# A change to a kernel

A Trainium2 kernel in raw Bass. Each change is traced through the code before it is run; then its result is given, and at the end why.

## The inputs

The reference program's inputs, by name, type and shape:

~~~text
x: float32 [2, 2048, 512]
ctx_768: float32 [2, 128, 384]
g_xattn: float32 [2]
g_ffn: float32 [2]
L0_xattn_Wq: float32 [512, 512]
L0_xattn_bq: float32 [512]
L0_xattn_Wkv: float32 [1024, 384]
L0_xattn_bkv: float32 [1024]
L0_xattn_Wo: float32 [512, 512]
L0_xattn_bo: float32 [512]
L0_ffn_w_router: float32 [512]
L0_ffn_W_qkv: float32 [1536, 512]
L0_ffn_W_out: float32 [512, 512]
L0_ffn_g1: float32 [512]
L0_ffn_g2: float32 [512]
L0_ffn_W1: float32 [1365, 512]
L0_ffn_W2: float32 [1365, 512]
L0_ffn_W3: float32 [512, 1365]
L1_xattn_Wq: float32 [512, 1024]
L1_xattn_Wk: float32 [384, 1024]
L1_xattn_Wv: float32 [384, 1024]
L1_xattn_Wo: float32 [1024, 512]
L1_xattn_bo: float32 [512]
L1_ffn_w1: float32 [2048, 512]
L1_ffn_conv_w: float32 [2048, 1, 3]
L1_ffn_conv_b: float32 [2048]
L1_ffn_w2: float32 [512, 2048]
~~~

## The kernel

This version passes the check below. Parts that the changes do not touch are left out, as marked.

~~~python
from contextlib import ExitStack, contextmanager
import numpy as np
import concourse.bass as bass
from concourse import mybir
ALU = mybir.AluOpType
ACT = mybir.ActivationFunctionType
AX = mybir.AxisListType
F32 = mybir.dt.float32
F32R = mybir.dt.float32r
BF16 = mybir.dt.bfloat16
I8 = mybir.dt.int8
I32 = mybir.dt.int32
P = 128
NB = 2
S = 2048
D = 512
KD = D // P
CTX = 128
DC = 384
KC = DC // P
H = 16
TILE = 512
# ... lines 23 to 25 left out
HG = 4
GROUPS = H // HG
CAP = 256
HALVES = CAP // P
SEL = NB * CAP
# ... lines 31 to 42 left out
    def sem(name):
        handles.append(nc.alloc_semaphore(name=prefix + name))
        return handles[-1]
# ... lines 46 to 71 left out
def constants(nc, ctx, io):
    c = {}
    def sb(name, shape, dt):
        c[name] = ctx.enter_context(nc.sbuf_tensor(name, shape, dt))
        return c[name]
    ident, identb = sb("ident", [P, P], F32), sb("identb", [P, P], BF16)
    ones = sb("ones", [P, P], F32)
    pick = sb("pick", [P, HG, P], BF16)
    half = sb("minus_half", [P, SUB], F32)
    graw, gates = sb("gates_raw", [P, 4], F32), sb("gates", [P, 4], F32)
    made, loaded = ctx.enter_context(nc.semaphore("const_made")), ctx.enter_context(nc.semaphore("gates_loaded"))
    tanhs = ctx.enter_context(nc.semaphore("gates_tanh"))
    with nc.Block() as block:
        @block.sync
        def _(sp):
            for n, name in enumerate(("g_xattn", "g_ffn")):
                sp.dma_start(graw[:, 2 * n:2 * n + 2],
                             io[name].rearrange("(a n) -> a n", a=1).to_broadcast([P, 2])).then_inc(loaded, 16)
        @block.gpsimd
        def _(pool):
            pool.memset(ident[:, :], 0.0).then_inc(made, 1)
            pool.memset(identb[:, :], 0.0).then_inc(made, 1)
            pool.memset(ones[:, :], 1.0).then_inc(made, 1)
            pool.memset(half[:, :], -0.5).then_inc(made, 1)
            pool.memset(pick[:, :, :], -1.0).then_inc(made, 1)
            pool.wait_ge(made, 5)
            for m in (ident, identb):
                pool.affine_select(out=m[:, :], in_=m[:, :], compare_op=ALU.not_equal, fill=1.0, base=0,
                                   pattern=[[-1, P]], channel_multiplier=1).then_inc(made, 1)
            pool.affine_select(out=pick[:, :, :], in_=pick[:, :, :], compare_op=ALU.is_ge, fill=0.0, base=0,
                               pattern=[[-P // HG, HG], [0, P]], channel_multiplier=1).then_inc(made, 1)
            pool.wait_ge(made, 8)
            pool.affine_select(out=pick[:, :, :], in_=pick[:, :, :], compare_op=ALU.is_ge, fill=0.0, base=1,
                               pattern=[[P // HG, HG], [0, P]], channel_multiplier=-1).then_inc(made, 1)
        @block.scalar
        def _(act):
            act.wait_ge(loaded, 32)
            act.activation(gates[:, :], graw[:, :], ACT.Tanh).then_inc(tanhs, 1)
# ... lines 110 to 117 stand in the diff
        sb = lambda n, s: ctx.enter_context(nc.sbuf_tensor(L["name"] + n, s, F32))
        inner, MT = L["inner"], L["inner"] // P
        self.io, self.L, self.ps = io, L, ps
        self.kh, self.kl, self.V = kept_tensors
        self.cT, self.wk, self.wv = sb("ctxT", [P, KC, NB * CTX]), sb("wk", [P, KC, inner]), sb("wv", [P, KC, inner])
# ... lines 123 to 135 stand in the diff
        sp.dma_start(self.cT[:, :, :], rows(io["ctxT"])).then_inc(self.loaded, 16)
        sp.dma_start(self.wk[:, :, :], rows(io[L["wk"]])).then_inc(self.loaded, 16)
        sp.dma_start(self.wv[:, :, :], rows(io[L["wv"]])).then_inc(self.loaded, 16)
        if L["bias"]:
            sp.dma_start(self.bk[:, :], io["bk0"]).then_inc(self.loaded, 16)
            sp.dma_start(self.bv[:, :], io["bv0"].rearrange("(a n) -> a n", a=1).to_broadcast([P, L["inner"]]))\
              .then_inc(self.loaded, 16)
    def multiply(self, pe):
        pe.wait_ge(self.loaded, 16 * self.n_loads)
        for n in range(self.MT + self.NV):
            if n >= 4:
                need(pe, self.kept_k, min(n - 3, self.MT))
                need(pe, self.kept_v, n - 3 - self.MT)
            for k in range(KC):
                if n < self.MT:
                    mm = pe.matmul(self.ps[:, n % 4, 0:NB * CTX], self.wk[:, k, n * P:(n + 1) * P],
                                   self.cT[:, k, :], start=k == 0, stop=k == KC - 1)
                else:
                    b, h = divmod(n - self.MT, self.NV // NB)
                    mm = pe.matmul(self.ps[:, n % 4, :], self.cT[:, k, b * CTX:(b + 1) * CTX],
                                   self.wv[:, k, h * TILE:(h + 1) * TILE], start=k == 0, stop=k == KC - 1)
            mm.then_inc(self.made, 1)
    def keep_k(self, act, tiles=None):
        for n in range(self.MT) if tiles is None else tiles:
            act.wait_ge(self.made, n + 1)
            src = self.ps[:, n % 4, 0:NB * CTX].rearrange("p (b c) -> p b c", b=NB)
            if self.L["bias"]:
                act.activation(self.kT[:, n, :, :], src, ACT.Identity, bias=self.bk[:, n:n + 1]).then_inc(self.kept_k, 1)
            else:
# ... lines 165 to 174 stand in the diff
            dve.wait_ge(self.made, self.MT + n + 1)
            cols = slice(h * TILE, (h + 1) * TILE)
            dve.tensor_tensor(self.V[:, b, cols], self.ps[:, (self.MT + n) % 4, :], self.bv[:, cols], ALU.add)\
               .then_inc(self.kept_v, 1)
    def keep_v(self, act, parts=None):
        for n in range(self.NV) if parts is None else parts:
            b, h = divmod(n, self.NV // NB)
# ... lines 182 to 197 stand in the diff
    QG = QT // GROUPS
    HT = P // dh
    name = L["name"]
    scale = float(dh) ** -0.5
# ... lines 202 to 208 stand in the diff
        X = sb("x", [P, SUB, D])
        R = [sb(f"res{i}", [P, SUB, D]) for i in range(2)]
        xt = [sb(f"xT{i}", [P, KD, P]) for i in range(2)]
        xh, xl = sb("xT_high", [P, KD, TILE], F32R), sb("xT_low", [P, KD, TILE], F32R)
        qh, ql = sb("q_high", [P, QT, TILE], F32R), sb("q_low", [P, QT, TILE], F32R)
        oT = [sb(f"oT{i}", [P, QT, TILE]) for i in range(2)]
        wq = oT[1][:, :, :].rearrange("p q n -> p (q n)").rearrange("p (k n) -> p k n", k=KD)
        pr = sb("probs", [P, HG, TILE])
# ... lines 217 to 219 left out
        mx = sb("mx", [P, SUB, HG])
        m2 = sb("m2", [P, SUB, P], BF16)
        mT = sb("mT", [P, TILE], BF16)
        post = L["post"]
        if post == "route":
# ... lines 225 to 228 left out
            tgf = cst["gates"][:, 2:3]
        else:
# ... lines 231 to 236 left out
            zeroed, edges = sem("zeroed"), sem("edges")
        st2, mv2 = sb("stats2", [P, SUB, BN]), sb("mv2", [P, SUB, 2])
        var2, rstd2 = sb("var2", [P, SUB]), sb("rstd2", [P, SUB])
        SC = ctx.enter_context(nc.psum_tensor(name + "SC", [P, HG, TILE], F32))
        PJ = ctx.enter_context(nc.psum_tensor(name + "PJ", [P, TILE], F32))
        stage = None if context else ContextStage(nc, ctx, sem, io, L, (kh, kl, V), SC)
# ... lines 243 to 246 left out
        mps = SC[:, HG - 1, 0:TILE // 2].bitcast(BF16)
# ... lines 248 to 254 left out
        x_tr, x_te, x_hi, x_lo = sem("x_transposed"), sem("xT_kept"), sem("xT_high"), sem("xT_low")
        q_mm, q_hi, q_ev = sem("q_made"), sem("q_high"), sem("q_ready")
        m_mm, m_mx, m_hi, m_lo, m_tr, m_te = (sem(n) for n in (
            "m_scores", "m_max", "m_hi", "m_lo", "m_transposed", "mT_ready"))
        s_mm, s_ex = sem("s_made"), sem("probs_ready")
        z_mm, pv, z_r, o_ok = sem("z_made"), sem("pv_made"), sem("rz_ready"), sem("oT_ready")
        w_mm, fin, biased = sem("out_made"), sem("x_added"), sem("res_biased")
        p_st, p_mv, p_var, p_rs, p_xn, p_done = (sem(n) for n in (
            "post_stats", "post_mv", "post_var", "post_rstd", "post_xn", "post_done"))
# ... lines 264 to 271 stand in the diff
        def _(sp):
            rows = lambda x: x.rearrange("(k p) n -> p k n", p=P)
            def load_x(lap, par):
                sp.dma_start(X[:, :, :], x_dr[par, lap]).then_inc(x_in, 16)
            load_x(0, 0)
            sp.dma_start(wq, rows(io[L["wq"]])).then_inc(w_in, 16)
            if L["bias"]:
                sp.dma_start(bq[:, :], io["bq0"]).then_inc(w_in, 16)
            if stage:
                stage.load(sp)
            sp.wait_ge(x_tr, SUB)
            load_x(0, 1)
            sp.dma_start(wo[:, :, :], rows(io[L["wo"]])).then_inc(b_in, 16)
            sp.dma_start(bo[:, :], io[L["bo"]].rearrange("(a n) -> a n", a=1).to_broadcast([P, D])).then_inc(b_in, 16)
# ... lines 286 to 288 left out
            if post == "quantise":
                sp.wait_ge(zeroed, 2)
# ... lines 291 to 315 left out
                if not is_last(lap, par, 3):
                    wait_apart(sp, x_tr, SUB * (n + 3), sp_passed)
                    load_x(lap + 1 + par, par ^ 1)
                if not (isinstance(lap, int) and n == 0):
                    store(lap - 1 + par, par ^ 1)
            run_steps(sp, step, 2)
            store(LAPS - 1, 1)
            for par in range(2):
                sp.wait_ge(stored[par], 48 * (LAPS + 1))
# ... lines 325 to 332 stand in the diff
            def ln_rstd(n):
                pool.wait_ge(ln_var, n + 1)
                pool.tensor_tensor(rstd[:, :], var[:, :], cst["minus_half"][:, :], ALU.pow).then_inc(ln_rs, 1)
            def low_x(n, c):
                pool.wait_ge(x_hi, SUB * n + c + 1)
                pool.tensor_tensor(xl[:, :, c * P:(c + 1) * P], xt[c % 2][:, :, :], xh[:, :, c * P:(c + 1) * P].bitcast(F32),
                                   ALU.subtract).then_inc(x_lo, 1)
            def post_rstd(n, c):
                pool.wait_ge(p_var, SUB * n + c + 1)
                pool.tensor_tensor(rstd2[:, c:c + 1], var2[:, c:c + 1], cst["minus_half"][:, 0:1], ALU.pow)\
# ... lines 343 to 349 left out
            if stage:
                stage.low_k(pool)
# ... lines 352 to 354 left out
            def step(lap, par):
                n = 2 * lap + par
                first = isinstance(lap, int) and n == 0
                for c in range(SUB):
# ... lines 359 to 363 left out
                    if not first:
# ... lines 365 to 377 left out
        def _(act):
            def keep_xT(n, c):
                act.wait_ge(x_tr, SUB * n + c + 1)
                need(act, x_lo, SUB * n + c - 1)
                act.activation(xt[c % 2][:, :, :], TX[:, :, :], ACT.Copy).then_inc(x_te, 1)
                act.wait_ge(x_te, SUB * n + c + 1)
                if c == 0:
                    need(act, q_mm, QT * n)
                act.activation(xh[:, :, c * P:(c + 1) * P], xt[c % 2][:, :, :], ACT.Copy).then_inc(x_hi, 1)
            def keep_mT(k):
                act.wait_ge(m_tr, k + 1)
                act.activation(mT[:, :], mps, ACT.Copy).then_inc(m_te, 1)
            def keep_q(n, m, bank=PJ):
                act.wait_ge(q_mm, QT * n + m + 1)
                if L["bias"]:
                    act.activation(qh[:, m, :], bank[:, :], ACT.Identity, bias=bq[:, m:m + 1]).then_inc(q_hi, 1)
                else:
                    act.activation(qh[:, m, :], bank[:, :], ACT.Copy).then_inc(q_hi, 1)
            for c in range(SUB):
                keep_xT(0, c)
            act.wait_ge(w_in, 32 if L["bias"] else 16)
            for k in range(KD):
                act.activation(wqh[:, k, :], wq[:, k, :], ACT.Copy).then_inc(wq_hi, 1)
            for m in range(QT):
# ... lines 402 to 404 left out
            if stage:
                stage.keep_k(act)
                stage.high_k(act)
            act.wait_ge(b_in, 48 if post == "route" else 32)
            for k in range(QT):
                act.activation(wo[:, k, :], wo[:, k, :], ACT.Copy, scale=tg).then_inc(wo_ok, 1)
            keep_mT(0)
            def step(lap, par):
# ... lines 413 to 420 stand in the diff
                            keep_q(n + 1, QG * j + t)
                    turn_x = j == GROUPS - 1 and not is_last(lap, par, 2)
                    if turn_x:
                        keep_xT(n + 2, 0)
                        keep_xT(n + 2, 1)
                    if j < GROUPS - 1 or not last:
                        keep_mT(GROUPS * n + j + 1)
                    if turn_x:
# ... lines 429 to 432 left out
        def _(pe):
            ident = cst["ident"]
            def transpose_x(n, c):
                pe.wait_ge(ln_x, SUB * n + c + 1)
                need(pe, x_te, SUB * n + c)
                for k in range(KD):
                    mm = pe.transpose(TX[:, k, :], X[:, c, k * P:(k + 1) * P], ident[:, :])
                mm.then_inc(x_tr, 1)
            def project_q(n, par, m, bank=PJ, banks=1):
                pe.wait_ge(x_hi, SUB * (n + 1))
                pe.wait_ge(x_lo, SUB * (n + 1))
                need(pe, q_ev, QT * n + m + 1 - banks)
# ... lines 445 to 449 left out
            def project_out(n, par, c, part, parts):
                if part == 0:
                    pe.wait_ge(o_ok, QT * (n + 1))
                for k in range(part * QT // parts, (part + 1) * QT // parts):
                    mm = pe.matmul(PJ[:, :], oT[par][:, k, c * P:(c + 1) * P], wo[:, k, :],
                                   start=k == 0, stop=k == QT - 1)
                if part == parts - 1:
                    mm.then_inc(w_mm, 1)
            def scores_for_max(n, par, j):
                pe.wait_ge(q_ev, QT * n + QG * (j + 1))
                for t in range(QG):
# ... lines 461 to 473 stand in the diff
                for c in range(SUB):
                    mm = pe.transpose(mps[:, c * P:(c + 1) * P], m2[:, c, :], cst["identb"][:, :])
                mm.then_inc(m_tr, 1)
            def weigh(n, par, j, t):
                if t:
                    pe.wait_ge(o_ok, QT * n + QG * j + t)
                for g in range(HG):
                    v = (HG * j + g) * dh + t * PV
                    mm = pe.matmul(OB[g * PV:(g + 1) * PV, :], V[:, par, v:v + PV], pr[:, g, :],
                                   start=True, stop=True)
                mm.then_inc(pv, 1)
            for c in range(SUB):
                transpose_x(0, c)
            pe.wait_ge(wq_hi, KD)
            pe.wait_ge(wq_lo, KD)
            for m in range(QT):
                project_q(0, 0, m, first_banks[m % 3], 3)
            for c in range(SUB):
                transpose_x(1, c)
# ... lines 493 to 499 stand in the diff
                n = 2 * lap + par
                first = isinstance(lap, int) and n == 0
                last = is_last(lap, par, 1)
                for j in range(GROUPS):
# ... lines 504 to 514 stand in the diff
                    pe.wait_ge(s_ex, H * n + HG * (j + 1))
                    if j < GROUPS - 1:
                        scores_for_max(n, par, j + 1)
                    elif not last:
                        scores_for_max(n + 1, par ^ 1, 0)
                    need(pe, o_ok, QT * n + QG * j)
                    for g in range(HG):
                        mm = pe.matmul(ZB[g * PV:(g + 1) * PV, :], cst["ones"][:, 0:PV], pr[:, g, :],
                                       start=True, stop=True)
                    mm.then_inc(z_mm, 1)
                    if QG > 1 and not last:
                        project_q(n + 1, par ^ 1, QG * j + 1)
# ... lines 527 to 533 left out
                    if more and (QG > 1 or first):
                        turn_maxima(GROUPS * n + j + 1)
                    if not first:
                        if j == 0:
                            pe.wait_ge(wo_ok, QT)
                        if not last:
                            pe.wait_ge(q_ev, QT * (n + 1) + QG * (j + 1))
# ... lines 541 to 543 left out
                        if more and QG == 1:
# ... lines 545 to 547 left out
                    if not first:
# ... lines 549 to 551 left out
                    if QG > 1:
# ... lines 553 to 558 left out
        def _(dve):
            def ln_stats(n, lap, par):
                dve.wait_ge(x_in, 16 * (n + 1))
                for c in range(SUB):
                    dve.bn_stats(stats[:, c, :], X[:, c, :]).then_inc(ln_st, 1)
# ... lines 564 to 568 left out
            def ln_apply(n, par):
                dve.wait_ge(ln_rs, n + 1)
                for c in range(SUB):
                    dve.tensor_scalar(X[:, c, :], X[:, c, :], mv[:, c, 0:1], rstd[:, c:c + 1],
                                      ALU.subtract, ALU.mult).then_inc(ln_x, 1)
# ... lines 574 to 583 left out
            def route(n, lap, par, c):
# ... lines 585 to 588 left out
                dve.tensor_scalar(N2[par][:, c, :], R[par][:, c, :], mv2[:, c, 0:1], rstd2[:, c:c + 1],
                                  ALU.subtract, ALU.mult).then_inc(p_xn, 1)
# ... lines 591 to 595 left out
            def quantise(n, lap, par, c):
# ... lines 597 to 600 left out
                dve.tensor_scalar(xn[:, :], R[par][:, c, :], mv2[:, c, 0:1], rstd2[:, c:c + 1],
                                  ALU.subtract, ALU.mult).then_inc(p_xn, 1)
                dve.wait_ge(p_xn, k)
                dve.tensor_reduce(am[:, c:c + 1], xn[:, :], AX.X, ALU.max, apply_absolute_value=True)\
# ... lines 605 to 615 left out
            def keep_q_low(n, m, bank=PJ):
                dve.wait_ge(q_hi, QT * n + m + 1)
                if L["bias"]:
                    dve.scalar_tensor_tensor(out=ql[:, m, :], in0=bank[:, :], scalar=bq[:, m:m + 1],
                                             in1=qh[:, m, :].bitcast(F32), op0=ALU.add, op1=ALU.subtract)\
                       .then_inc(q_ev, 1)
                else:
                    dve.tensor_tensor(ql[:, m, :], bank[:, :], qh[:, m, :].bitcast(F32), ALU.subtract)\
# ... lines 624 to 626 left out
            for k in range(KD):
                dve.wait_ge(wq_hi, k + 1)
                dve.tensor_tensor(wql[:, k, :], wq[:, k, :], wqh[:, k, :].bitcast(F32), ALU.subtract).then_inc(wq_lo, 1)
            ln_stats(1, 0, 1)
            ln_apply(1, 1)
            dve.wait_ge(m2z, 1)
            for m in range(QT):
                keep_q_low(0, m, first_banks[m % 3])
            if stage:
# ... lines 636 to 644 stand in the diff
                dve.tensor_copy(m[:, :, :, 0], mx[:, :, :]).then_inc(m_hi, 1)
                dve.wait_ge(m_hi, k + 1)
                dve.tensor_tensor(m[:, :, :, 1], mx[:, :, :], m[:, :, :, 0], ALU.subtract).then_inc(m_lo, 1)
            def divide(n, par, j, t):
                dve.wait_ge(pv, QT * n + QG * j + t + 1)
                dve.tensor_tensor(oT[par][:, QG * j + t, :], OB[:, :], rz[:, :], ALU.mult).then_inc(o_ok, 1)
            maxima(0)
            def step(lap, par):
                n = 2 * lap + par
                first = isinstance(lap, int) and n == 0
                ahead, last = not is_last(lap, par, 2), is_last(lap, par, 1)
                for j in range(GROUPS):
                    k = GROUPS * n + j + 1
                    if not last:
                        keep_q_low(n + 1, QG * j)
                    if j < GROUPS - 1 or not last:
                        maxima(k)
                    if QG > 1 and not last:
                        keep_q_low(n + 1, QG * j + 1)
# ... lines 664 to 667 left out
                    if QG == 1 and not first:
                        add_out(n - 1, lap - 1 + par, par ^ 1, j)
                    if not first and j:
# ... lines 671 to 675 left out
                    if QG > 1:
                        divide(n, par, j, 1)
                    if QG > 1 and not first:
                        add_out(n - 1, lap - 1 + par, par ^ 1, j)
                if not first:
# ... lines 681 to 685 left out
LAYER0 = dict(name="A_", dh=32, inner=512, bias=True, gate=0, wk="WkT0", wv="WvT0", wq="WqT0", wo="WoT0", bo="bo0",
              x="x", out="x1_d", post="route")
LAYER1 = dict(name="D_", dh=64, inner=1024, bias=False, gate=1, wk="Wk1", wv="Wv1", wq="Wq1", wo="Wo1", bo="bo1",
              x="x1_d", out="x3_d", post="quantise")
def layout(a):
    a = {k: np.asarray(v) for k, v in a.items()}
    c = np.ascontiguousarray
    kv = a["L0_xattn_Wkv"].reshape(H, 2, 32, DC)
    bkv = a["L0_xattn_bkv"].reshape(H, 2, 32)
    return {
        "x": c(a["x"].reshape(NB * S, D)), "ctxT": c(a["ctx_768"].reshape(NB * CTX, DC).T),
# ... lines 697 to 703 left out
        "Wq1": a["L1_xattn_Wq"], "Wk1": a["L1_xattn_Wk"], "Wv1": a["L1_xattn_Wv"], "Wo1": c(a["L1_xattn_Wo"].reshape(GROUPS, HG, 2, 32, D).transpose(0, 2, 1, 3, 4).reshape(H * 64, D)),
# ... lines 705 to 711 left out
def weight_buffers(nc, ctx, sem, mean):
    sb = lambda n, s, d=F32: ctx.enter_context(nc.sbuf_tensor("W_" + n, s, d))
    return {"raw": [sb(f"raw{i}", [P, WW]) for i in range(2)], "whole": [sb(f"whole{i}", [P, WW], BF16) for i in range(2)],
            "tot": sb("tot", [P, WP]), "sums": sb("sums", [P, 2]), "inv": sb("inv", [P, 2]), "mean": mean,
            "magic": sb("magic", [P, 1]),
            "loaded": [sem(f"w_loaded{i}") for i in range(2)], "stored": [sem(f"w_stored{i}") for i in range(2)],
            **{n: sem("w_" + n) for n in ("summed", "spread", "folded", "means", "inverse", "rounded", "capped",
                                          "ready", "magic_ok")}}
def load_piece(sp, io, wb, i):
# ... lines 721 to 728 left out
    sp.dma_start(w, source).then_inc(wb["loaded"][i % 2], 16)
def measure_piece(act, wb, i):
    act.wait_ge(wb["loaded"][i % 2], 16 * (i // 2 + 1))
# ... lines 732 to 734 left out
def weight_means(dve, wb, spread):
    dve.wait_ge(wb["spread"], 1)
    dve.tensor_reduce(wb["sums"][:, :], spread.rearrange("p (w q) -> p w q", w=2), AX.X, ALU.add)\
# ... lines 738 to 743 left out
def round_piece(act, wb, i):
    act.wait_ge(wb["loaded"][i % 2], 16 * (WH + i // 2 + 1))
    act.activation(wb["raw"][i % 2][:, :], wb["raw"][i % 2][:, :], ACT.Identity, bias=wb["magic"][:, :],
                   scale=wb["inv"][:, i // WH:i // WH + 1]).then_inc(wb["rounded"], 1)
def cap_piece(dve, wb, i):
    raw = wb["raw"][i % 2][:, :]
    dve.wait_ge(wb["rounded"], i + 1)
    dve.tensor_scalar(raw, raw, ROUND, 1.0, ALU.subtract, ALU.min).then_inc(wb["capped"], 1)
# ... lines 752 to 759 left out
def choose_tokens(nc, io, cst, idx, xs, base, prefetch, context):
    NC = S // P
    ON_ACT = 6
    with stage_semaphores(nc, "B_") as sem, ExitStack() as ctx:
        sb = lambda n, s, d=F32: ctx.enter_context(nc.sbuf_tensor("B_" + n, s, d))
# ... lines 765 to 768 left out
        before, places = sb("before", [P, P]), sb("places", [P, CAP])
# ... lines 770 to 774 left out
        loaded, rows, turned, cols = sem("consts"), sem("rows"), sem("turned"), sem("cols")
        zeroed, counted, ranked, hots = sem("zeroed"), sem("counted"), sem("ranked"), sem("hots")
        kps = ctx.enter_context(nc.psum_tensor("B_kps", [P, 4, TILE], F32))
        stage = ContextStage(nc, ctx, sem, io, LAYER1, context, kps)
        negated, relus, signs = sem("negated"), sem("relus"), sem("signs")
        found, conv, ready, got = sem("found"), sem("conv"), sem("idx_ready"), sem("gathered")
        with nc.Block() as block:
            @block.sync
            def _(sp):
                sp.dma_start(s_rc[:, :], io["scores_d"].rearrange("(c p) -> c p", p=P)).then_inc(rows, 16)
                for b in range(NB):
                    sp.dma_start(s_row[:, b, :], io["scores_d"][b * S:(b + 1) * S].rearrange("(a n) -> a n", a=1)
                                 .to_broadcast([P, S])).then_inc(rows, 16)
                sp.dma_start(before[:, :], io["c_before"]).then_inc(loaded, 16)
                sp.dma_start(places[:, :], io["c_places"].to_broadcast([P, CAP])).then_inc(loaded, 16)
                sp.dma_start(tokf[:, :, :], io["c_tok"]).then_inc(loaded, 16)
                stage.load(sp)
                prefetch(sp)
            @block.tensor
            def _(pe):
                pe.wait_ge(rows, 16 * (1 + NB))
                pe.transpose(tps[:, :], s_rc[:, :], cst["ident"][0:NB * NC, 0:NB * NC]).then_inc(turned, 1)
                stage.multiply(pe)
# ... lines 798 to 805 left out
            def _(dve):
                dve.memset(parts[:, :, :], 0.0).then_inc(zeroed, 1)
# ... lines 808 to 810 left out
                dve.wait_ge(loaded, 48)
                dve.tensor_copy(tok[:, :, :], tokf[:, :, :]).then_inc(cols, 1)
                dve.wait_ge(cols, 2)
                dve.wait_ge(zeroed, 1)
                for b in range(NB):
# ... lines 816 to 833 left out
                    dve.tensor_reduce(rank[:, b * NC:(b + 1) * NC], parts[:, b * NC:(b + 1) * NC, :], AX.X, ALU.add)\
# ... lines 835 to 838 left out
                    for c in range(NC):
                        dve.tensor_scalar(hot[:, c, :], places[:, :], rank[:, b * NC + c:b * NC + c + 1], None,
# ... lines 841 to 849 left out
            def _(act):
                def compare(b):
                    for i, c in enumerate(range(NC - ON_ACT, NC)):
                        n = b * NC + c
                        for side, (cols_, scale, bias, sign) in enumerate((
                                (slice(0, c * P), -1.0, s_col, -1.0), (slice(c * P, S), 1.0, s_neg, 1.0))):
# ... lines 856 to 863 left out
                        if done < stage.MT:
                            stage.keep_k(act, [done])
                        elif done < stage.MT + stage.NV:
                            stage.keep_v(act, [done - stage.MT])
                act.wait_ge(zeroed, 1)
# ... lines 869 to 872 left out
                stage.high_k(act)
            @block.gpsimd
            def _(pool):
                stage.low_k(pool)
# ... lines 877 to 882 left out
def choice_layer(nc, io, cst, context, mean):
    NS = NB * HALVES
    HD = D // H
    QT = D // P
    scale = float(HD) ** -0.5
    tgf = cst["gates"][:, 2:3]
    with stage_semaphores(nc, "C_") as sem, ExitStack() as ctx:
        sb = lambda n, s, d=F32: ctx.enter_context(nc.sbuf_tensor("C_" + n, s, d))
# ... lines 891 to 897 left out
        def prefetch(sp):
            rows = lambda x: x.rearrange("(k p) n -> p k n", p=P)
            for n, g in enumerate(("g1", "g2")):
                sp.dma_start(gf[:, n, :], io[g].rearrange("(a n) -> a n", a=1).to_broadcast([P, D])).then_inc(w_in, 16)
            sp.dma_start(maskf[:, :, :], io["c_masks"]).then_inc(w_in, 16)
            sp.dma_start(wqkv[:, :, :], rows(io["WqkvT"])).then_inc(w_in, 16)
            sp.dma_start(wout[:, :, :], rows(io["WoutT"])).then_inc(w_in, 16)
            sp.dma_start(w1[:, :, :], rows(io["W1T"])).then_inc(w_in, 16)
            sp.dma_start(w2[:, :, :], rows(io["W2T"])).then_inc(w_in, 16)
        choose_tokens(nc, io, cst, idx, xs, base, prefetch, context)
# ... lines 908 to 922 left out
        def norm_pool(pool, ve, sc):
            pool.wait_ge(ve, 1)
            pool.tensor_tensor(rs[:, :], ss[:, :], cst["minus_half"][:, 0:NS], ALU.pow).then_inc(sc, 1)
# ... lines 926 to 932 left out
        made, ev, q_low, kz_zero = sem("qkv_made"), sem("qkv_kept"), sem("q_low"), sem("kz_zeroed")
        attn = ctx.enter_context(ExitStack())
        sb2 = lambda n, s, d=F32: attn.enter_context(nc.sbuf_tensor("C_" + n, s, d))
        qh, ql = sb2("q_high", [P, QT, SEL], F32R), sb2("q_low", [P, QT, SEL], F32R)
        kv = sb2("kv", [P, 2 * QT, SEL])
        kT, V = kv[:, 0:QT, :], kv[:, QT:2 * QT, :]
        kzh, kzl = ([sb2(f"kz_{n}{i}", [P, HG, CAP], F32R) for i in range(2)] for n in ("high", "low"))
        with nc.Block() as block:
            @block.vector
            def _(dve):
# ... lines 943 to 950 left out
            def _(pool):
                norm_pool(pool, ve, sc)
                for part in (*kzh, *kzl):
                    pool.memset(part[:, :, :].bitcast(F32), 0.0).then_inc(kz_zero, 1)
            @block.tensor
            def _(pe):
                pe.wait_ge(w_in, 16 * 7)
                transpose_pe(pe, out, turned)
                for n in range(3 * QT):
                    pe.wait_ge(kept, KD)
                    if n >= 8:
                        pe.wait_ge(ev, n - 7)
                        pe.wait_ge(q_low, min(n - 7, QT))
# ... lines 964 to 971 left out
                    mm.then_inc(made, 1)
            @block.scalar
            def _(act):
                for k in range(KD):
                    act.wait_ge(turned, k + 1)
                    act.activation(hT[:, k, :], PS[:, k, :], ACT.Copy).then_inc(kept, 1)
                for n in range(3 * QT):
                    act.wait_ge(made, n + 1)
                    out = qh[:, n, :] if n < QT else kv[:, n - QT, :]
                    act.activation(out, PS[:, n % 8, :], ACT.Copy).then_inc(ev, 1)
        units = [(b, j) for b in range(NB) for j in range(QT)]
        W = CAP + P
        oT = hT
        mx, m2 = sb2("mx", [P, HALVES, HG]), sb2("m2", [P, HALVES, P], BF16)
        mT, pr, rz = sb2("mT", [P, CAP], BF16), sb2("pr", [P, HG, W]), sb2("rz", [P, CAP])
        names = ("kz_high", "kz_low", "m_scores", "m_max", "m_hi", "m_lo", "m_turned", "mT_ready", "s_made", "probs",
                 "pv", "rz", "oT", "m2_zeroed")
        kz_h, kz_l, m_mm, m_mx, m_hi, m_lo, m_tr, m_te, s_mm, s_ex, pv, z_r, o_ok, m2z = (sem("2" + n) for n in names)
# ... lines 990 to 992 left out
        rows = lambda g: slice(g * HD, (g + 1) * HD)
        with nc.Block() as block:
            @block.sync
            def _(sp):
# ... lines 997 to 1001 left out
            def _(pe):
                identb = cst["identb"]
                def scores_for_max(n):
                    b, j = units[n]
                    q, k = qh[:, j, b * CAP:(b + 1) * CAP], kzh[n % 2]
                    pe.wait_ge(kz_h, HG * (n + 1))
# ... lines 1008 to 1019 left out
                for n, (b, j) in enumerate(units):
                    k = (kzh[n % 2], kzl[n % 2])
                    toks = slice(b * CAP, (b + 1) * CAP)
                    late = slice(b * CAP + P, (b + 1) * CAP)
                    pe.wait_ge(m_lo, n + 1)
# ... lines 1025 to 1028 left out
                    pe.wait_ge(kz_l, HG * (n + 1))
                    need(pe, s_ex, HG * n)
                    for g in range(HG):
# ... lines 1032 to 1038 left out
                        pe.matmul(PS[:, g, CAP:W], identb[:, :], lo, start=False, stop=True).then_inc(s_mm, 1)
                    if n + 1 < len(units):
                        scores_for_max(n + 1)
                    pe.wait_ge(s_ex, HG * (n + 1))
# ... lines 1043 to 1051 left out
            def _(act):
# ... lines 1053 to 1059 left out
                for n in range(len(units)):
                    act.wait_ge(m_tr, n + 1)
                    act.activation(mT[:, :], mps, ACT.Copy).then_inc(m_te, 1)
                    for g in range(HG):
                        act.wait_ge(s_mm, HG * n + g + 1)
# ... lines 1065 to 1071 left out
            def _(pool):
                for n, (b, j) in enumerate(units):
                    if n >= 2:
                        pool.wait_ge(s_mm, HG * (n - 1))
                    for g in range(HG):
                        pool.wait_ge(kz_h, HG * n + g + 1)
                        need(pool, kz_l, HG * n + g)
                        pool.tensor_tensor(kzl[n % 2][rows(g), g, :], kT[rows(g), j, b * CAP:(b + 1) * CAP],
                                           kzh[n % 2][rows(g), g, :].bitcast(F32), ALU.subtract).then_inc(kz_l, 1)
            @block.vector
            def _(dve):
                def maxima(n):
                    dve.wait_ge(m_mm, n + 1)
                    dve.tensor_reduce(mx[:, 0, :], PS[:, MB, :].rearrange("p (g x) -> p g x", g=HG), AX.X, ALU.max)\
                       .then_inc(m_mx, 1)
                    dve.tensor_reduce(mx[:, 1, :], PS[:, MB + 1:MB + 3, :].rearrange("p i (g x) -> p (i g) x", x=CAP),
                                      AX.X, ALU.max).then_inc(m_mx, 1)
                    dve.wait_ge(m_mx, 2 * n + 2)
                    need(dve, m_tr, n)
                    d = m2[:, :, :].rearrange("p h (g x) -> p h g x", g=HG)
                    dve.tensor_copy(d[:, :, :, 0], mx[:, :, :]).then_inc(m_hi, 1)
                    dve.wait_ge(m_hi, n + 1)
                    dve.tensor_tensor(d[:, :, :, 1], mx[:, :, :], d[:, :, :, 0], ALU.subtract).then_inc(m_lo, 1)
                dve.memset(m2[:, :, :], 0.0).then_inc(m2z, 1)
# ... lines 1096 to 1106 left out
        made, added, based = sem("o_made"), sem("o_added"), sem("o_based")
        stat, ve, sc, out, turned, kept = (sem("3" + n) for n in ("stat", "var", "rstd", "normed", "turned", "hT"))
        with nc.Block() as block:
            @block.sync
            def _(sp):
# ... lines 1112 to 1118 left out
            def _(pe):
                pe.matmul(PS[:, 0, 0:WP], cst["ones"][:, :], wb["tot"][:, :], start=True, stop=True)\
                  .then_inc(wb["spread"], 1)
                for n in range(NS):
# ... lines 1123 to 1125 left out
                    mm.then_inc(made, 1)
                transpose_pe(pe, out, turned)
            @block.vector
            def _(dve):
                weight_means(dve, wb, PS[:, 0, 0:WP])
                for n in range(NS):
                    dve.wait_ge(made, n + 1)
# ... lines 1133 to 1138 left out
            def _(pool):
# ... lines 1140 to 1142 left out
            def _(act):
                for k in range(KD):
                    act.wait_ge(turned, k + 1)
                    act.activation(hT[:, k, :], PS[:, k, :], ACT.Copy).then_inc(kept, 1)
        made1, made2, silu, gated, made3, summed, put = (sem("4" + n) for n in (
            "gate_made", "up_made", "silu", "gated", "down_made", "summed", "scattered"))
        with ExitStack() as c4:
            sg = c4.enter_context(nc.sbuf_tensor("C_silu", [P, 2, SEL], F32))
            with nc.Block() as block:
                @block.sync
                def _(sp):
# ... lines 1154 to 1160 left out
                def _(pe):
# ... lines 1162 to 1179 left out
                def _(act):
# ... lines 1181 to 1189 left out
                def _(dve):
# ... lines 1191 to 1203 left out
                def _(pool):
# ... lines 1205 to 1220 left out
def ternary_layer(nc, io, cst, mean):
    tg = cst["gates"][:, 3:4]
    with stage_semaphores(nc, "E_") as sem, ExitStack() as ctx:
        sb = lambda n, s, d=F32: ctx.enter_context(nc.sbuf_tensor("E_" + n, s, d))
# ... lines 1225 to 1252 left out
        AT = dict(biggest=3, turn_max=5, units=4, spread=6, quant=(6, 7, 8, 9), out=(9, 11, 13, 15), add=(10, 12, 14),
                  turn=3, edges=7, halo=8)
# ... lines 1255 to 1262 left out
        def _(sp):
# ... lines 1264 to 1301 left out
        def _(pe):
            identb, ident = cst["identb"], cst["ident"]
            def turn(n, lap, par):
# ... lines 1305 to 1346 left out
            def step(lap, par):
                n = 2 * lap + par
                first = isinstance(lap, int) and n == 0
# ... lines 1350 to 1375 left out
        def _(pool):
# ... lines 1377 to 1405 left out
        def _(act):
            def keep_xT(n, par):
                act.wait_ge(x_tr, n + 1)
                act.activation(XT[par][:, :, 0:TILE], TX[:, :, :], ACT.Copy).then_inc(x_te, 1)
                act.wait_ge(h_tr, n + 1)
                act.activation(XT[par][:, :, TILE:TILE + 2], ht, ACT.Copy).then_inc(x_te, 1)
            def to_bf16(n, c):
                act.wait_ge(q8, SUB * n + c + 1)
                need(act, o_mm, SUB * (n - 1) + c + 1)
                toks = slice(c * P, (c + 1) * P)
                act.activation(yb[:, :, toks], y8[:, :, toks], ACT.Copy).then_inc(qb, 1)
# ... lines 1417 to 1424 left out
            def step(lap, par):
                n = 2 * lap + par
                first = isinstance(lap, int) and n == 0
# ... lines 1428 to 1452 left out
        def _(dve):
# ... lines 1454 to 1479 left out
            def quantise(n, par, c):
                dve.wait_ge(sp_mm, n + 1)
                need(dve, qb, SUB * (n - 1) + c + 1)
                toks = slice(c * P, (c + 1) * P)
# ... lines 1484 to 1495 left out
            def step(lap, par):
                n = 2 * lap + par
                first = isinstance(lap, int) and n == 0
# ... lines 1499 to 1534 left out
def program(nc, io):
    with ExitStack() as ctx:
        cst = constants(nc, ctx, io)
# ... lines 1538 to 1561 left out
~~~

## The check

Each version is built for the chip and then run in the instruction-level simulator with its race detector on. The run must end, and the outputs must be finite and agree with the reference within bounds. A version can fail by a data race, a semaphore race, a deadlock, NaN or inf, wrong values, a read of memory that it has not written, or a refusal by the build. The simulator fills memory that was never written with NaN and refuses most reads of bytes that still belong to an earlier tile. The race detector takes semaphore waits and drains, with what follows from them, as order. Queue order serves between TensorE's matmuls and transposes, except in the row-tile case below; on another engine it does not order a compute instruction's write after an earlier compute instruction's read, whatever the distance. It also counts as data races, when nothing orders them, two engines on one PSUM bank and 32-partition quadrant, reads included; two matmuls from different row tiles of one tiling mode into one bank and quadrant; and two Pool instructions in which different Q7 cores both read or both write the same 16 partitions, the cores being counted from each operand's start partition. A wait on an engine's compute instruction covers its earlier compute instructions. Most reads of SBUF or PSUM bytes last written under another tensor's name are refused, padding included.

## Change 1, to the kernel above

~~~diff
--- before.py
+++ after.py
@@ -110,8 +110,7 @@
     return c
 def context_tensors(nc, ctx, L):
     sb = lambda n, s, d: ctx.enter_context(nc.sbuf_tensor(L["name"] + n, s, d))
-    QT, KZ = L["inner"] // P, P // L["dh"] if L["dh"] < P // 2 else 1
-    kh, kl = (sb(n, [P, QT, NB, KZ, CTX], F32R) for n in ("k_high", "k_low"))
+    kh, kl = (sb(n, [P, L["inner"] // P, NB, CTX], F32R) for n in ("k_high", "k_low"))
     return kh, kl, sb("V", [P, NB, L["inner"]], F32)
 class ContextStage:
     def __init__(self, nc, ctx, sem, io, L, kept_tensors, ps):
@@ -123,13 +122,10 @@
         self.kT = sb("kT", [P, MT, NB, CTX])
         if L["bias"]:
             self.bk, self.bv = sb("bk", [P, MT]), sb("bv", [P, inner])
-        self.loaded, self.made, self.kept_k, self.kept_v, self.zeroed, self.high, self.low = (
-            sem("kv_" + n) for n in ("loaded", "made", "kept_k", "kept_v", "zeroed", "high", "low"))
+        self.loaded, self.made, self.kept_k, self.kept_v, self.high, self.low = (
+            sem("kv_" + n) for n in ("loaded", "made", "kept_k", "kept_v", "high", "low"))
         self.MT, self.NV = MT, NB * (inner // TILE)
         self.n_loads = 5 if L["bias"] else 3
-        self.padded = L["dh"] < P // 2
-        self.places = [(slice(r * L["dh"], (r + 1) * L["dh"]), r) for r in range(P // L["dh"])] if self.padded \
-            else [(slice(0, P), 0)]
     def load(self, sp):
         rows = lambda x: x.rearrange("(k p) n -> p k n", p=P)
         io, L = self.io, self.L
@@ -165,10 +161,7 @@
                 act.activation(self.kT[:, n, :, :], src, ACT.Copy).then_inc(self.kept_k, 1)
     def high_k(self, act):
         act.wait_ge(self.kept_k, self.MT)
-        if self.padded:
-            act.wait_ge(self.zeroed, 2)
-        for rows, r in self.places:
-            act.activation(self.kh[rows, :, :, r, :], self.kT[rows, :, :, :], ACT.Copy).then_inc(self.high, 1)
+        act.activation(self.kh[:, :, :, :], self.kT[:, :, :, :], ACT.Copy).then_inc(self.high, 1)
     def keep_v_biased(self, dve):
         for n in range(self.NV):
             b, h = divmod(n, self.NV // NB)
@@ -182,16 +175,10 @@
             act.wait_ge(self.made, self.MT + n + 1)
             act.activation(self.V[:, b, h * TILE:(h + 1) * TILE], self.ps[:, (self.MT + n) % 4, :], ACT.Copy)\
                .then_inc(self.kept_v, 1)
-    def zero(self, pool):
-        if self.padded:
-            for part in (self.kh, self.kl):
-                pool.memset(part[:, :, :, :, :].bitcast(F32), 0.0).then_inc(self.zeroed, 1)
     def low_k(self, pool):
-        for i, (rows, r) in enumerate(self.places):
-            pool.wait_ge(self.high, i + 1)
-            pool.tensor_tensor(self.kl[rows, :, :, r, :], self.kT[rows, :, :, :],
-                               self.kh[rows, :, :, r, :].bitcast(F32), ALU.subtract).then_inc(self.low, 1)
-            pool.wait_ge(self.low, i + 1)
+        pool.wait_ge(self.high, 1)
+        pool.tensor_tensor(self.kl[:, :, :, :], self.kT[:, :, :, :], self.kh[:, :, :, :].bitcast(F32), ALU.subtract)\
+            .then_inc(self.low, 1)
 def attention(nc, io, cst, L, context=None):
     dh, inner = L["dh"], L["inner"]
     QT = inner // P
@@ -202,7 +189,6 @@
     tg = cst["gates"][:, L["gate"]:L["gate"] + 1]
     with stage_semaphores(nc, name) as sem, ExitStack() as ctx:
         sb = lambda n, s, d=F32: ctx.enter_context(nc.sbuf_tensor(name + n, s, d))
-        KZ = HT if dh < P // 2 else 1
         kh, kl, V = context or context_tensors(nc, ctx, L)
         wqh, wql, wo = sb("wq_high", [P, KD, inner], F32R), sb("wq_low", [P, KD, inner], F32R), sb("wo", [P, QT, D])
         bq, bo = sb("bq", [P, QT]), sb("bo", [P, D])
@@ -264,8 +250,11 @@
         p_am, p_ra, p_i8, p_bf = (sem(n) for n in ("post_amax", "post_ramax", "post_int8", "post_bf16"))
         x_dr, out_dr = tile_view(io[L["x"]]), tile_view(io[L["out"]])
         def heads_of(t):
-            return [(t * HT + r, slice(0, P) if KZ > 1 else slice(r * dh, (r + 1) * dh), r if KZ > 1 else 0)
-                    for r in range(HT)]
+            return [(t * HT + r, slice(r * dh, (r + 1) * dh)) for r in range(HT)]
+        done_order = [g for turn in range(QG) for g in range(turn, HG, QG)]
+        def pick_rows(g):
+            first = g * PV // dh * dh
+            return slice(first, first + dh)
         PV = P // HG
         block = ctx.enter_context(nc.Block())
         @block.sync
@@ -325,8 +314,6 @@
         @block.gpsimd
         def _(pool):
             pool.memset(m2[:, :, :], 0.0).then_inc(m2z, 1)
-            if stage:
-                stage.zero(pool)
             if post == "quantise":
                 pool.memset(zb, 0.0).then_inc(zeroed, 1)
                 pool.memset(zf, 0.0).then_inc(zeroed, 1)
@@ -413,8 +400,8 @@
                 n = 2 * lap + par
                 last = is_last(lap, par, 1)
                 for j in range(GROUPS):
-                    for g in range(HG):
-                        act.wait_ge(s_mm, H * n + HG * j + g + 1)
+                    for i, g in enumerate(done_order):
+                        act.wait_ge(s_mm, H * n + HG * j + i + 1)
                         act.activation(pr[:, g, :], SC[:, g, :], ACT.Exp, scale=scale).then_inc(s_ex, 1)
                     if not is_last(lap, par, 1):
                         for t in range(QG):
@@ -461,13 +448,8 @@
                     i = QG * j + t
                     for c in range(SUB):
                         toks = slice(c * P, (c + 1) * P)
-                        if KZ > 1:
-                            mm = pe.matmul(SC[:, c, :], qh[:, i, toks],
-                                           kh[:, i, par, :, :].rearrange("p h x -> p (h x)"), start=True, stop=True)
-                        else:
-                            for g, f, _ in heads_of(t):
-                                mm = pe.matmul(SC[:, g, toks], qh[f, i, toks], kh[f, i, par, 0, :],
-                                               start=True, stop=True)
+                        for g, f in heads_of(t):
+                            mm = pe.matmul(SC[:, g, toks], qh[f, i, toks], kh[f, i, par, :], start=True, stop=True)
                 mm.then_inc(m_mm, 1)
             def turn_maxima(k):
                 pe.wait_ge(m_lo, k + 1)
@@ -493,7 +475,7 @@
             if stage:
                 stage.multiply(pe)
                 pe.wait_ge(stage.kept_v, stage.NV)
-                pe.wait_ge(stage.low, len(stage.places))
+                pe.wait_ge(stage.low, 1)
             scores_for_max(0, 0, 0)
             turn_maxima(0)
             def step(lap, par):
@@ -504,11 +486,12 @@
                     pe.wait_ge(m_te, GROUPS * n + j + 1)
                     for t in range(QG):
                         i = QG * j + t
-                        for g, f, z in heads_of(t):
-                            for k, q, start in ((kh, qh, True), (kl, qh, False), (kh, ql, False)):
-                                pe.matmul(SC[:, g, :], k[f, i, par, z, :], q[f, i, :], start=start, stop=False)
-                            pe.matmul(SC[:, g, :], cst["pick"][:, g, :], mT[:, :], start=False, stop=True)\
-                              .then_inc(s_mm, 1)
+                        for k, q, start in ((kh, qh, True), (kl, qh, False), (kh, ql, False)):
+                            for g, f in heads_of(t):
+                                pe.matmul(SC[:, g, :], k[f, i, par, :], q[f, i, :], start=start, stop=False)
+                    for g in done_order:
+                        pe.matmul(SC[:, g, :], cst["pick"][pick_rows(g), g, :], mT[pick_rows(g), :],
+                                  start=False, stop=True).then_inc(s_mm, 1)
                     if not last:
                         need(pe, fin, SUB * (n - 1) + j)
                         project_q(n + 1, par ^ 1, QG * j)
@@ -636,9 +619,8 @@
                 stage.keep_v_biased(dve)
             def maxima(k):
                 dve.wait_ge(m_mm, k + 1)
-                dve.tensor_reduce(mx[:, :, :], SC[:, :, :].rearrange(
-                    "p c (g x) -> p c g x" if KZ > 1 else "p g (c x) -> p c g x", x=CTX),
-                    AX.X, ALU.max).then_inc(m_mx, 1)
+                dve.tensor_reduce(mx[:, :, :], SC[:, :, :].rearrange("p g (c x) -> p c g x", x=CTX),
+                                  AX.X, ALU.max).then_inc(m_mx, 1)
                 dve.wait_ge(m_mx, k + 1)
                 need(dve, m_tr, k)
                 m = m2[:, :, :].rearrange("p c (g x) -> p c g x", g=HG)
~~~

### Trace

1. Hunks in order.
- `context_tensors`: `kh`, `kl` lose the KZ axis and become `[P, inner//P, NB, CTX]`.
- `ContextStage.__init__`: semaphore `zeroed`, `padded` and `places` go.
- `high_k`: one ACT copy into `kh`, with one increment of `high`.
- `zero` is removed; `low_k` becomes one Pool subtract with one increment of `low`.
- `attention`: `KZ` goes; `heads_of` yields pairs (g, rows); `done_order` and `pick_rows` are new.
- gpsimd block: the call `stage.zero(pool)` goes.
- ACT step: Exp walks `done_order`, waiting `s_mm` at `H*n+HG*j+i+1`.
- `scores_for_max`: always per-head row slices, into `SC[:, g, toks]`.
- PE prologue: `stage.low` is awaited at 1.
- PE step: score matmuls run with k outside g; then four pick matmuls in `done_order`, on `pick_rows(g)` of `pick` and `mT`.
- `maxima`: only the `"p g (c x) -> p c g x"` view remains.

2. Are the smaller context tensors written fully before their reads? `high_k` waits `kept_k` at MT and copies all of `kT` to `kh`, 128 partitions, every index. `low_k` waits `high` >= 1 and writes all of `kl`. PE waits `stage.low` at 1, and `low` follows `high`. With no padding left there is nothing to zero, and no printed wait on `zeroed` belonging to the stage remains: the `zeroed` in `attention` is its own semaphore for `quantise`. In `choose_tokens` the stage is built with LAYER1 and calls `high_k` and `low_k` once each, so the count of 1 is right. Closed by `pool.wait_ge(self.high, 1)`.

3. Layer 0 constants: dh=32, inner=512, QT=4, GROUPS=4, QG=1, HT=4, PV=32. `heads_of(0)` gives g=0..3 with rows 0:32, 32:64, 64:96, 96:128. `done_order` is 0,1,2,3. `pick_rows(g)`: first = g*32//32*32 = 32g, so the same rows as head g. Starts of 0/32/64/96 are legal tile positions on the TensorE page.

4. Does dropping the other pick rows lose anything? `pick` keeps -1.0 where the partition p satisfies p - 32g >= 0 and 1 + 32g - p >= 0, that is p = 32g and 32g+1 only; the second select uses `base=1`, so only these two rows survive. `mT` rows 32g and 32g+1 are the high and low halves that `maxima` writes in `m[:, :, :, 0]` and `m[:, :, :, 1]`. Both rows lie inside 32g:32g+32, so the value is complete for layer 0. For layer 1, dh=64: `pick_rows` gives g=0 -> 0:64, g=1 -> 0:64, g=2 -> 64:128, g=3 -> 64:128. Rows 32, 33 lie in 0:64, and rows 64, 65 and 96, 97 in 64:128. Nothing nonzero is lost.

5. Layer 0 banks. In the score loop, bank 0 gets row tile 0, bank 1 tile 32, bank 2 tile 64, bank 3 tile 96, for all three products; the pick matmul of bank g then uses tile 32g too. Each bank keeps one row tile, so queue order serves. `start=True` comes on the first product of each bank, and a clear touches only its own 2 KiB bank, so interleaving g inside k harms no other bank's accumulation. `scores_for_max` likewise pairs bank g with tile 32g.

6. Layer 0 hand-over to ACT: pick g increments `s_mm`; for n=0, j=0 ACT waits 1,2,3,4 and reads banks 0,1,2,3 in that order. A wait covers PE's earlier instructions, so bank g is finished. A middle trip, n=3, j=2: waits 57..60, matching 48+8+i+1. PE then waits `s_ex` at H*n+HG*(j+1) before writing SC again. The reuse of bank 3 by the `mps` transposes is a full-height operation, not of the 32-row mode, and is behind `m_lo`. No fault in layer 0.

7. `maxima` in layer 0: `SC[:, g, c*128+x]` is read as p c g x, reduced on x, into `mx[:, c, g]`, shape [P, SUB, HG]. That matches how `scores_for_max` now lays the scores. It waits `m_mm`, attached to the last matmul (c=3, g=3), which covers the earlier ones. Fine.

8. Layer 1: dh=64, inner=1024, QT=8, QG=2, HT=2. `heads_of(0)` = (0, rows 0:64), (1, rows 64:128); `heads_of(1)` = (2, 0:64), (3, 64:128). `done_order`: turn 0 gives 0, 2; turn 1 gives 1, 3. So the picks are issued as g = 0, 2, 1, 3, on rows 0:64, 64:128, 0:64, 64:128. Is each bank still served by one row tile?
- Bank 0: scores tile 0, pick tile 0. Same.
- Bank 1: scores rows 64:128, pick rows 0:64. Different.
- Bank 2: scores rows 0:64, pick rows 64:128. Different.
- Bank 3: scores 64:128, pick 64:128. Same.

9. Does anything order the two in banks 1 and 2? For n=0, j=0 the queue is: t=0, six matmuls alternating banks 0 and 1; t=1, six alternating banks 2 and 3; then pick 0, pick 2, pick 1, pick 3. The lines between `pe.wait_ge(m_te, ...)` and the picks hold no wait. Bank 2's last score is `kh[0:64]` by `ql[0:64]`, two instructions before `pe.matmul(SC[:, 2, :], pick[64:128, 2, :], mT[64:128, :])`. Both contract over 64 rows, give 128 output columns and cover all four quadrants of the bank: one tiling mode, two row tiles, one bank. The Trainium skill's PSUM page says different row tiles may not access one bank at the same time, and that software must synchronise them; it measured the collision error or silently wrong sums.

10. Could queue order rescue it? The check lets queue order serve between TensorE instructions except across row tiles, and lists exactly this pair as a data race. The TensorE page says that matmuls on distinct row groups run concurrently with starts about 4 ns apart, so issue order does not separate them. Before the change the pick had `cst["pick"][:, g, :]` over 128 rows, another mode than the 64-row scores; now both are 64 rows. Semaphore `s_mm` is only awaited by ACT, after the pick.

11. Remaining layer 1 places. ACT's `done_order` matches the picks' increments: i=1 waits count 2 and reads bank 2. `scores_for_max` keeps bank g on tile r. Between rounds, `pe.wait_ge(s_ex, ...)` orders old picks before new scores. Whether an unprinted line still names `KZ` or `places` cannot be told from the text.

12. Weighing. Layer 0, which runs first, closes everywhere looked at. Layer 1 has banks 1 and 2 of every group written from two 64-row tiles with no wait between, on every schedule. The values would be right if the hardware serialised, so the first report should be the PSUM bank conflict between a score matmul and a pick matmul, a data race. Forecast: failure by B.

Verdict before the run: it fails with a data race (chance of passing: 5 in 100).

### Result

The version failed with a data race.

~~~text
PsumBankConflict: PSUM bank conflict (core 0): PE WRITE(D_SC) and the earlier PE WRITE(D_SC) both use PSUM bank 2, partitions 0-31, and nothing orders them: the earlier instruction is PE instruction #3107 and engine PE is only synchronized with PE instructions through #3096. PSUM collision: two Tensor Engine matmuls from different row tiles (stationary operands at SBUF partitions 0 and 64, tiling mode 64x128) write the same PSUM bank quadrant (partitions 0-127 and 0-127) without ordering. The PE array runs different row tiles of one tiling mode concurrently; on trn2 this is NRT error 1004 (PSUM_COLLISION) at 4 or more fp32 columns per matmul and silently wrong sums at 1-2 columns.
Prior Instruction I-7341 :  PE Matmult out=[dt.float32@D_SC_set+1024:[[2048, 128], [1, 512]]] in=[dt.float32r@D_q_low_set+512:[[4096, 64], [1, 512]], dt.float32r@D_k_high_set+256:[[2048, 64], [1, 128]]] start_tensor_calc=False stop_tensor_calc=False tile_size=(64, 128) tile_position=(0, 0) 
Current Instruction I-7344 :  PE Matmult out=[dt.float32@D_SC_set+1024:[[2048, 128], [1, 512]]] in=[dt.bfloat16@D_mT_set+32768:[[512, 64], [1, 512]], dt.bfloat16@pick_set+33024:[[512, 64], [1, 128]]] start_tensor_calc=False stop_tensor_calc=True tile_size=(64, 128) tile_position=(64, 0)  update:S[D_s_made]++1
~~~

## Trying a fix

Steps 8 and 9 found this fault: I-7341 is bank 2's last score product at tile (0, 0), I-7344 its pick matmul at (64, 0), mode 64x128. Numbering the maxima by position in `done_order` moves each pick onto its head's row tile; bank 1 is cured too.

~~~diff
--- before.py
+++ after.py
@@ -450,5 +450,6 @@
                         toks = slice(c * P, (c + 1) * P)
                         for g, f in heads_of(t):
-                            mm = pe.matmul(SC[:, g, toks], qh[f, i, toks], kh[f, i, par, :], start=True, stop=True)
+                            mm = pe.matmul(SC[:, done_order.index(g), toks], qh[f, i, toks], kh[f, i, par, :],
+                                           start=True, stop=True)
                 mm.then_inc(m_mm, 1)
             def turn_maxima(k):
@@ -490,6 +491,6 @@
                             for g, f in heads_of(t):
                                 pe.matmul(SC[:, g, :], k[f, i, par, :], q[f, i, :], start=start, stop=False)
-                    for g in done_order:
-                        pe.matmul(SC[:, g, :], cst["pick"][pick_rows(g), g, :], mT[pick_rows(g), :],
+                    for s, g in enumerate(done_order):
+                        pe.matmul(SC[:, g, :], cst["pick"][pick_rows(s), s, :], mT[pick_rows(s), :],
                                   start=False, stop=True).then_inc(s_mm, 1)
                     if not last:
~~~

In layer 1, heads 0, 2, 1, 3 take maxima slots 0 to 3, so picks use rows 0:64, 0:64, 64:128, 64:128, matching their scores. Layer 0 is unchanged. The maxima scores now meet other row tiles in banks 1 and 2 across phases, but the waits on `s_ex`, `m_lo` and `m_te` separate them. Counts and space stay. A fault in left-out layer 1 lines remains the main risk. Chance of passing: 88 in 100.

The patched version passed the check.

The run confirms the renumbering for both layers; it was not run on a chip. The patch cures the fault: `pick_rows(s)` now gives 0:64, 0:64, 64:128, 64:128 for heads 0, 2, 1, 3. It adds no wait and gives up no row slice. The two edits depend on each other, and neither was tested alone. "each pick" is too many: heads 0 and 3 already matched. No other printed place needs mending.

## Why change 1 failed

The rule that decides the case comes from the check and the message: queue order does not serve across row tiles of one tiling mode, so the matmuls of that mode into one bank and quadrant must stay on one row tile or have a wait or a drain between the tiles.

The old pick spanned all 128 rows, so it was not a row tile of the 64-row mode.

On trn2 such a pair can raise the collision error or give wrong sums; whether these two, with two matmuls between them, overlap in time there was not measured.

The trace in hindsight. The forecast before the first run was right. Step 8 decided it by listing score rows against pick rows bank by bank; steps 9 and 10 added the missing wait and the shared tiling mode, and the message confirms both for bank 2.

Step 9 holds one false count: "two instructions before". From the last bank 2 score to pick 2 the distance is three: the score of bank 3, pick 0, pick 2.

Bank 1, also named there, is not in the message; the patched version moves its pick to rows 64:128. Step 11 left unprinted uses of `KZ` or `places` open; the patched version built and passed, which settles that doubt.

To carry over. When a matmul into PSUM is cut to a row slice, compare its start partition, bank by bank, with that of the other matmuls of the same tiling mode that write the bank and quadrant with no wait or drain between, for every head size the code serves.
